# A change to a kernel

A Trainium2 kernel in raw Bass. Each change is traced through the code before it is run; then its result is given, and at the end why.

## The inputs

From the reference program:

~~~python
kernel_name = 'mk_flamingo_gated_d1_seqx_r4_4e9aef'
~~~

The reference program's inputs, by name, type and shape:

~~~text
x: float32 [8, 256, 256]
ctx_1024: float32 [8, 256, 256]
g_xattn: float32 [1]
g_ffn: float32 [1]
L0_xattn_Wq: float32 [256, 256]
L0_xattn_bq: float32 [256]
L0_xattn_Wk: float32 [256, 256]
L0_xattn_bk: float32 [256]
L0_xattn_Wv: float32 [256, 256]
L0_xattn_bv: float32 [256]
L0_xattn_Wo: float32 [256, 256]
L0_xattn_bo: float32 [256]
L0_ffn_cn_w1: float32 [256, 256]
L0_ffn_cn_b1: float32 [256]
L0_ffn_cn_w2: float32 [256, 128]
L0_ffn_cn_b2: float32 [128]
L0_ffn_cn_w3: float32 [128, 64]
L0_ffn_cn_b3: float32 [64]
L0_ffn_cn_w4: float32 [64, 1]
L0_ffn_cn_b4: float32 [1]
L0_ffn_gc_w1: float32 [256, 128]
L0_ffn_gc_b1: float32 [128]
L0_ffn_gc_w2: float32 [128, 64]
L0_ffn_gc_b2: float32 [64]
L0_ffn_gc_w3: float32 [64, 1]
L0_ffn_gc_b3: float32 [1]
L0_ffn_adaptive_range: float32 [1]
~~~

## The kernel

This version passes the check below. Parts that the changes do not touch are left out, as marked.

~~~python
import concourse.bass as bass
from concourse import mybir
from contextlib import ExitStack
FP32 = mybir.dt.float32
F32R = mybir.dt.float32r
ALU = mybir.AluOpType
ACT = mybir.ActivationFunctionType
AX = mybir.AxisListType
P = 128
B, S, D = 8, 256, 256
H = 16
DK = D // H
C = D // P
TC = S // P
# ... lines 15 to 21 left out
RING = 3
# ... lines 23 to 27 left out
TP = 2 * TC
# ... lines 29 to 31 left out
LAG = {"A": -1, "B": 1, "C": 2, "D": 3, "E": 4}
LAST = B + 1
TAIL = B + 2
class At:
    def __init__(self, base):
        self.base, self.u, self.ring = base, base % 2, base % RING
    def n(self):
        return self.base
    def back(self, n):
        return At(self.base - n)
    def count(self, per, more):
        return per * self.base + more
    def count_of_parity(self, per):
        return per * (self.base // 2 + 1)
    def count_stacked(self, o):
        uses = self.base // RING
        return STACKED * (uses + 1) + (16 * uses if o == 0 else 0)
class Step:
    def __init__(self, base):
        self.base = base
# ... lines 52 to 56 left out
def run_steps(step):
    for s in range(1, LAST + 1):
        step(Step(s))
def build(nc, x, ctx_in, g_xattn, g_ffn, wq, bq, wk, bk, wv, bv, wo, bo,
          w1, b1, w2, b2, w3, b3, w4, b4, gw1, gb1, gw2, gb2, gw3, gb3, arange, out):
    with ExitStack() as stack:
# ... lines 63 to 71 left out
        xr = place("xr", 0, [P, B, TC, D], FP32)
        mixed = place("mixed", 2, [P, PAIRS, TP, D], FP32)
        tw = place("tw", 4, [P, B, TC, D], FP32)
        rooms_at = -(-nc.sbuf_base // 32) * 32
        sb("rooms", [P, 10, 2 * D])
        room = lambda name, i, shape, dt: nc.alloc_sbuf_tensor_at(name, shape, dt, offset=rooms_at + i * 2 * D * 4)
        wkv_hi, wkv_lo = (room(f"wkv_{part}", 2 * i, [P, 2, C, D], F32R) for i, part in enumerate(("hi", "lo")))
        ct_hi, ct_lo = (room(f"ct_{part}", 4 + 2 * i, [P, 2, C, S], F32R) for i, part in enumerate(("hi", "lo")))
        wq_t = room("wq_t", 8, [P, C, D], FP32)
        x_t = room("x_t", 9, [P, C, S], FP32)
        uv_2 = room("uv_2", 0, [P, TP, 2 * D], FP32)
        uv_0 = [room(f"uv_0{k}", i, [P, 2 * D], FP32) for k, i in enumerate((4, 6, 8, 9))]
# ... lines 84 to 88 left out
        wo_hi, wo_lo = (sb(f"wo_{part}", [P, C, D], F32R) for part in ("hi", "lo"))
        w1_sb = sb("w1_sb", [P, C, D])
# ... lines 91 to 93 left out
        uv_hi = sb("uv_hi", [P, C, 2 * D], F32R)
        uv_lo = sb("uv_lo", [P, C, 2 * D], F32R)
# ... lines 96 to 101 left out
        bo_bc = sb("bo_bc", [P, D])
# ... lines 103 to 112 left out
        x_in = sb("x_in", [P, B, TC, D])
        c_in = sb("c_in", [P, 2, TC, D])
        xn = sb("xn", [P, TC, D])
# ... lines 116 to 129 left out
        o_n = sb("o_n", [P, TC, D])
        x_b = sb("x_b", [P, TC, D])
        x2n = sb("x2n", [P, TC, D])
        ot_hi, ot_lo = (sb(f"ot_{part}", [P, C, S], F32R) for part in ("hi", "lo"))
        rden = sb("rden", [P, TC, 2, 4])
        stats2 = sb("stats2", [P, TC, 6])
        var_eps2 = sb("var_eps2", [P, TC])
        x2 = sb("x2", [P, B, TC, D])
        w_raw = x2[:, 0:4, :, :]
# ... lines 139 to 146 left out
        uv = [[uv_0[k][:, :] for k in range(TP)],
              [c_in[:, 0, :, :].rearrange("p t d -> p (t d)"), c_in[:, 1, :, :].rearrange("p t d -> p (t d)"),
               xn[:, :, :].rearrange("p t d -> p (t d)"), o_t[:, 0, 0:2, :].rearrange("p g s -> p (g s)")],
              [uv_2[:, k, :] for k in range(TP)],
              [x_in[:, k, :, :].rearrange("p t d -> p (t d)") for k in range(TP)]]
# ... lines 152 to 165 left out
        bank = [stack.enter_context(nc.psum_tensor(f"bank{i}", [P, 512], FP32)) for i in range(8)]
        st_bank, s1_bank, pv_bank, misc = bank[0:2], bank[2:4], bank[4], bank[5:8]
        l1_bank, uv_bank, l2_bank, gl_bank, l3_bank, l4_bank = bank[0:2], bank[2:4], bank[4], bank[5], bank[6], bank[7]
        names = """ident_done half_neg_done params_in gates_in small_in bias_in w_tp_ready w_t_copied tanh_done
            prep_done gates_ready w4_zeroed ones_done v_zeroed v_ones aggr_done rstd_added rstd_done xn_done
            c_tp_ready ct_hi_done x_tp_ready x_t_copied
            k_ready k_hi_done k_lo_done q_ready q_hi_done q_lo_done v_ready v_done
            s1_ready s1_maxed max_hi_done max_parts_done max_tp_ready max_t_copied
            st_ready exp_done pv_done o_t_copied o_tp_ready rden_done o_normed o_nt_ready o_nt_copied
            xb_done y_ready x2_done aggr2_done rstd2_added rstd2_done x2n_done x2_tp_ready state_ready
            l1_ready g1_done l2_ready g2_done l3_ready g3_done l4_ready tanh_z_done coup_done
            x_hi_done x_parts_done uv_ready uv_done mixed_done xr_done tw_done gl_ready gl_done base_done signs_done
            w_lo_done ct_lo_done bv_repeated wo_bv_ready wo_bv_added out_scaled coefficients_done w1_split ot_lo_done""".split()
# ... lines 179 to 181 left out
        stacked = [[sem(f"stacked{u}{o}") for o in range(C)] for u in range(RING)]
# ... lines 183 to 191 left out
        part_scaled = sem("part_scaled")
        (ident_done, half_neg_done, params_in, gates_in, small_in, bias_in, w_tp_ready, w_t_copied, tanh_done,
         prep_done, gates_ready, w4_zeroed, ones_done, v_zeroed, v_ones, aggr_done, rstd_added, rstd_done, xn_done,
         c_tp_ready, ct_hi_done, x_tp_ready, x_t_copied,
         k_ready, k_hi_done, k_lo_done, q_ready, q_hi_done, q_lo_done, v_ready, v_done,
         s1_ready, s1_maxed, max_hi_done, max_parts_done, max_tp_ready, max_t_copied,
         st_ready, exp_done, pv_done, o_t_copied, o_tp_ready, rden_done, o_normed, o_nt_ready, o_nt_copied,
         xb_done, y_ready, x2_done, aggr2_done, rstd2_added, rstd2_done, x2n_done, x2_tp_ready,
         state_ready, l1_ready, g1_done, l2_ready, g2_done, l3_ready, g3_done, l4_ready, tanh_z_done, coup_done,
         x_hi_done, x_parts_done, uv_ready, uv_done, mixed_done, xr_done, tw_done, gl_ready, gl_done, base_done,
          signs_done, w_lo_done, ct_lo_done, bv_repeated, wo_bv_ready, wo_bv_added, out_scaled, coefficients_done, w1_split, ot_lo_done) = [sem_of[n] for n in names]
        FIRST_USES = [
            [],
            [("v", "B", v_done, 1, 1), ("c_t", "A", ct_lo_done, 1, 1), ("k", "A", k_lo_done, 2, 2)],
            [("x_t", "A", x_t_copied, 1, 1), ("max0", "B", max_t_copied, 2, 1), ("q", "A", q_lo_done, 2, 2)],
# ... lines 207 to 233 stand in the diff
            i = [u[0] for u in order].index(use)
            if turn is not None:
                pe.wait_ge(turn[0], turn[1])
# ... lines 237 to 243 stand in the diff
                    break
                pe.wait_ge(signal, at.count(per, more))
                break
            return bank_for(use, order_batch(st, use))
        def order_batch(st, use):
            return next(st.batch(u[1]) for order in USES for u in order if u[0] == use)
        def max_bank(at, use):
            return bank_for(use, at)
        def projected(at, use, c):
            return st_bank["qk".index(use)] if at.base == 0 and c == 1 else bank_for(use, at)
        def max_psum(b, j, i):
            return st_bank[i] if b.base == 0 and j % 2 else s1_bank[i]
        def uv_psum(n):
            return misc[1] if n < TP else uv_bank[n % 2]
        weight_bank = [pv_bank, misc[0], pv_bank, misc[0]]
        def flat(x):
            return x[:, :, :].rearrange("p c n -> p (c n)")
# ... lines 261 to 267 stand in the diff
        def factor(b, i, t):
            return coef[:, b // 2, i, b % 2, t:t + 1]
        block = stack.enter_context(nc.Block())
        @block.sync
        def _(sp):
            def load_x(at):
                sp.dma_start(x_in[:, at.n(), :, :],
                             x[at.n(), :, :].rearrange("(t p) d -> p t d", p=P)).then_inc(x_loaded[at.base], 16)
            def load_context(at):
                if at.base >= 2:
                    sp.wait_ge(c_tp_ready, at.back(2).count(1, 1))
                sp.dma_start(c_in[:, at.u, :, :],
                             ctx_in[at.n(), :, :].rearrange("(t p) d -> p t d", p=P)).then_inc(c_loaded[at.u], 16)
            def stack_part(at, stack, i, part, o):
                sp.dma_start(stack[at.ring][i:P:PARTS, o * HC // 2:(o + 1) * HC // 2, :].bitcast(FP32),
                             part[:, at.u, o, :].bitcast(FP32)).then_inc(stacked[at.ring][o], 16)
            def stack_queries(at, blocks):
                if 0 in blocks:
                    if at.base < RING:
                        sp.wait_ge(q_zeroed[at.ring], HC if at.ring else 1)
                    else:
                        sp.wait_ge(st_ready, at.back(RING).count(16, 16))
                        sp.wait_ge(zeros_done, 1)
                        sp.dma_start(q_st[at.ring][MAX_ROWS[0]:P:GROUP_ROWS, :, :].bitcast(FP32), zeros[:, :].unsqueeze(1).to_broadcast([2, HC, S])).then_inc(stacked[at.ring][0], 16)
# ... lines 292 to 295 left out
                sp.wait_ge(q_lo_done, at.count(2, 1 + blocks[-1]))
                for o in blocks:
                    stack_part(at, q_st, 1, q_lo, o)
            def stack_keys(at, blocks):
                if at.base < RING:
                    sp.wait_ge(k_ones[at.ring], HC if at.ring else 1)
# ... lines 302 to 306 left out
                sp.wait_ge(k_lo_done, at.count(2, 1 + blocks[-1]))
                for o in blocks:
                    stack_part(at, k_st, 2, k_lo, o)
            def store_max(at, half):
                if at.base == B - 2 and half == 0:
                    return
                sp.wait_ge(max_t_copied, at.count(2, half + 1))
                for i in range(2):
                    sp.dma_start(q_st[at.ring][MAX_ROWS[i]:P:GROUP_ROWS, half * (HC // 2):(half + 1) * (HC // 2), :].bitcast(FP32),
# ... lines 316 to 366 left out
            for b in (0, 1, 3, 2):
                for t in range(TC):
                    sp.wait_ge(finished[b][t], 1)
                sp.dma_start(out[b, :, :].rearrange("(t p) d -> p t d", p=P), x2[:, b, :, :]).then_inc(stored, 16)
            for b, t in ((5, 0), (4, 0), (5, 1), (4, 1), (6, 0), (6, 1), (7, 1)):
                sp.wait_ge(finished[b][t], 1)
                sp.dma_start(out[b, t * P:(t + 1) * P, :], x2[:, b, t, :]).then_inc(stored, 16)
            sp.wait_ge(stored, 16 * 12)
        @block.gpsimd
        def _(pool):
# ... lines 377 to 414 left out
            def load_ffn():
                load_small(((b1_sb[:, 0:1], b1[0:P].rearrange("(p a) -> p a", a=1)),
                            (b1_sb[:, 1:2], b1[P:D].rearrange("(p a) -> p a", a=1)),
# ... lines 418 to 441 left out
            def residual(d):
                pool.wait_ge(gates_ready, 1)
                if d.base >= 1:
                    pool.wait_ge(x2_done, d.count(1, 0))
# ... lines 446 to 449 left out
            def normalize_output(d):
# ... lines 451 to 453 left out
                for t in range(TC):
                    last = nc.gpsimd.tensor_scalar(x2n[:, t, :], x2[:, d.n(), t, :], mean_all[:, d.n(), t:t + 1],
                                                   rstd_all[:, d.n(), t:t + 1], ALU.subtract, ALU.mult)
                last.then_inc(x2n_done, 1)
            Q = D // 4
            def unfold(b):
                pool.wait_ge(rstd2_done, b + 1)
                for t in range(TC):
                    last = nc.gpsimd.tensor_scalar(xr[:, b, t, :], x2[:, b, t, :], mean_all[:, b, t:t + 1],
# ... lines 463 to 469 left out
            def step(st):
                a, d = st.batch("A"), st.batch("D")
                if d:
                    residual(d)
                if st.base == LAST:
                    pool.wait_ge(st_ready, 16 * (B - 1))
                    unfold(0)
                if st.base == 1:
                    input_scale(At(2))
                    normalize_input(At(2))
                    low_second(0, o_n, q_hi, q_lo, q_lo_done)
                    low_second(1, x_b, k_hi, k_lo, k_lo_done)
# ... lines 482 to 510 left out
            nc.gpsimd.tensor_scalar(x2[:, b, t, :], x2[:, b, t, :], factor(b, 0, t), factor(b, 1, t), ALU.mult, ALU.add
# ... lines 512 to 514 left out
            nc.gpsimd.tensor_tensor(x2[:, b, t, :], x2[:, b, t, :], tw[:, b, t, :], ALU.add).then_inc(finished[b][t], 1)
        @block.tensor
        def _(pe):
            pe.wait_ge(ident_done, 2)
            def transpose_weight(i, psum):
# ... lines 520 to 526 left out
                for ci in range(C):
                    for co in range(C):
                        last = nc.tensor.transpose(psum[:, ci * D + co * P:ci * D + (co + 1) * P],
# ... lines 530 to 552 left out
            def project_row(psum, pairs, ready, t):
                product(psum[:, t * D:(t + 1) * D], [(src[:, t * P:(t + 1) * P], w) for src, w in pairs]).then_inc(ready, 1)
            def project_rows(psum, pairs, ready):
                for t in range(TC):
                    last = product(psum[:, t * D:(t + 1) * D], [(src[:, t * P:(t + 1) * P], w) for src, w in pairs])
                last.then_inc(ready, 1)
            def max_product(b, j, i, t):
                psum = max_psum(b, j, i)
                rows = slice(i * GROUP_ROWS, (i + 1) * GROUP_ROWS - 1)
                return nc.tensor.matmul(psum[:, t * S:(t + 1) * S],
                                        q_st[b.ring][rows, j, t * P:(t + 1) * P], k_st[b.ring][rows, j, :],
                                        start=True, stop=True)
            def exp_product(c, j, e, i):
                g, t = j // 2, j % 2
                rows = slice(e * GROUP_ROWS, (e + 1) * GROUP_ROWS)
                return nc.tensor.matmul(st_bank[e][:, i * S:(i + 1) * S],
                                        k_st[c.ring][rows, 2 * g + i, t * P:(t + 1) * P], q_st[c.ring][rows, 2 * g + i, :],
                                        start=True, stop=True)
            def max_bank_free(b, j, n):
# ... lines 572 to 575 left out
                elif j == 1:
                    pe.wait_ge(q_lo_done, 2)
                    pe.wait_ge(k_lo_done, 2)
# ... lines 579 to 583 left out
            def scores(b, c, j):
                if b and j % 4 == 0:
                    pe.wait_ge(stacked[b.ring][j // 4], b.count_stacked(j // 4))
# ... lines 587 to 610 left out
            def times_values(c, j):
                g, t = j // 2, j % 2
                pe.wait_ge(exp_done, c.count(16, 2 * j + 2))
                if j == 0:
                    pe.wait_ge(v_done, c.count(1, 1))
                if j == 0 and c.base == 0:
                    pe.wait_ge(max_t_copied, 2)
# ... lines 618 to 627 left out
            def transpose_max(st, at, half, use):
                pe.wait_ge(max_parts_done, at.count(2, half + 1))
                psum = max_bank(at, use)
                if use == "max0" or at.base > 0:
                    free_bank(pe, st, use)
                nc.tensor.transpose(psum[0:2 * HC * TC, 0:P],
                                    max_parts[:, half, :, :, :, :].bitcast(FP32).rearrange("p a c h t -> p (a c h t)"),
                                    ident[:, :]).then_inc(max_tp_ready, 1)
            def transpose_outputs(st, d, half):
                pe.wait_ge(o_t_copied, d.count(2, half + 1))
                psum = free_bank(pe, st, "o_a" if half == 0 else "o_b")
# ... lines 639 to 643 left out
            def products(p, k):
                n = TP * p + k
                if k == 0:
                    pe.wait_ge(x_parts_done, 2 * (p + 1))
                if n == 0:
                    pe.wait_ge(w1_split, 8)
                    pe.wait_ge(x_t_copied, B)
                elif n < TP:
                    pe.wait_ge(uv_done, n)
                elif n == TP:
                    pe.wait_ge(s1_maxed, 16 * B)
                elif n >= TP + 2:
                    pe.wait_ge(uv_done, n - 1)
                i = 0
                for x_part, w_part in ((x_hi, uv_hi), (x_hi, uv_lo), (x_lo, uv_hi)):
                    for ci in range(C):
                        last = nc.tensor.matmul(uv_psum(n)[:, :], x_part[p % 2][ci][:, k // TC, k % TC * P:(k % TC + 1) * P],
                                                w_part[:, ci, :], start=(i == 0), stop=(i == 3 * C - 1))
                        i += 1
                last.then_inc(uv_ready, 1)
            def layer1(n):
                p = n % PAIRS
                if n < PAIRS:
                    pe.wait_ge(uv_done, TP * (p + 1))
# ... lines 668 to 675 left out
                for co in range(C):
                    for k in range(TP):
# ... lines 678 to 688 left out
            def layer3(n):
                pe.wait_ge(g2_done, n + 1)
                if n == 0:
                    pe.wait_ge(state_ready, 2 * (B - 1))
# ... lines 693 to 698 left out
            def layer4(n):
                pe.wait_ge(g3_done, n + 1)
                if n == 0:
                    pe.wait_ge(x2_done, B - 1)
# ... lines 703 to 708 left out
            def output_bias():
                pe.wait_ge(bv_repeated, C)
                pe.wait_ge(w_lo_done, 3)
                product(misc[0][:, 0:D], [(x2n[:, ci, 0:P], part[:, ci, :].bitcast(FP32)) for part in (wo_hi, wo_lo) for ci in range(C)]
                        ).then_inc(wo_bv_ready, 1)
            def transpose_context(st, a):
                pe.wait_ge(c_loaded[a.u], a.count_of_parity(16))
                transposes(free_bank(pe, st, "c_t"), c_in[:, a.u, :, :], c_tp_ready)
            def transpose_x(st, a):
                pe.wait_ge(xn_done, a.count(1, 1))
                transposes(free_bank(pe, st, "x_t"), xn, x_tp_ready)
            def project_k(st, a, blocks=range(C)):
                pe.wait_ge(ct_lo_done, a.count(1, 1))
# ... lines 722 to 727 left out
            def project_v(st, b, t):
                if b.base == 0:
                    pe.wait_ge(w_t_copied, 2)
                    pe.wait_ge(w_lo_done, 2)
                psum = free_bank(pe, st, "v") if t == 0 else bank_for("v", b)
                project_row(psum, times_kv((ct_hi[:, b.u, :, :], ct_lo[:, b.u, :, :]), 1), v_ready, t)
            def transpose_normed(st, d):
                pe.wait_ge(o_normed, d.count(2, 2))
                transposes(free_bank(pe, st, "o_nt"), o_n, o_nt_ready)
            def project_y(st, d):
                pe.wait_ge(ot_lo_done, d.count(1, 1))
                project_rows(free_bank(pe, st, "y"), times_o((ot_hi, ot_lo)), y_ready)
            def transpose_state(st, e):
                pe.wait_ge(x2n_done, e.count(1, 1))
                transposes(free_bank(pe, st, "x2_t"), x2n, x2_tp_ready)
            def step(st):
                a, b, c, d, e = (st.batch(x) for x in STAGES)
                for j in range(8):
                    scores(b, c, j)
                    if j == 0 and d:
                        times_value_pair(d, 4)
                        times_value_pair(d, 6)
                    if j == 4 and c:
                        times_value_pair(c, 0)
                        times_value_pair(c, 2)
                    if j == 6 and st.base == LAST:
                        times_value_pair(c, 4)
                    if j == 1:
                        if c:
# ... lines 757 to 787 stand in the diff
                        if j == 1:
                            project_q(Step(0), At(1))
                        if j == 2:
                            project_k(Step(0), At(1))
                        if j == 3:
                            transpose_x(st, a)
                        if j == 4:
                            project_v(st, b, 0)
                            project_v(st, b, 1)
                            transpose_max(st, b, 0, "max0")
                        if j == 5:
                            transpose_context(st, a)
                        if j == 6:
# ... lines 801 to 808 stand in the diff
                        products(2, j - 6)
            for _ in range(WARM):
                nc.tensor.transpose(misc[1][:, 0:P], ident[:, :], ident[:, :])
            transpose_weight(0, weight_bank[0])
            transpose_weight(1, weight_bank[1])
            transpose_context(Step(-1), At(0))
            transpose_x(Step(-1), At(0))
            pe.wait_ge(wq_copied, 1)
            pe.wait_ge(w_t_copied, 1)
            pe.wait_ge(w_lo_done, 1)
            for o in range(C):
                project_q(Step(-1), At(0), (o,))
                project_k(Step(-1), At(0), (o,))
            transpose_weight(2, weight_bank[2])
# ... lines 823 to 826 left out
            tail, last = Step(TAIL), At(B - 1)
# ... lines 828 to 830 left out
            products(2, 2)
# ... lines 832 to 840 left out
            products(2, 3)
# ... lines 842 to 844 left out
            pe.wait_ge(x2_done, B)
            transposes(misc[0], x2n, x2_tp_ready)
            layer2(2)
            pe.wait_ge(state_ready, 2 * B)
# ... lines 849 to 852 left out
            products(3, 0)
            pe.wait_ge(gl_done, 1)
            nc.tensor.matmul(gl_bank[0:64, 64:64 + B], gw2_sb[:, :], gh1[:, :], start=True, stop=True).then_inc(gl_ready, 1)
            products(3, 1)
            pe.wait_ge(gl_done, 2)
            nc.tensor.matmul(gl_bank[:, 128:128 + B], gw3_rep[:, :], gh2[:, :], start=True, stop=True).then_inc(gl_ready, 1)
            products(3, 2)
            products(3, 3)
# ... lines 861 to 876 left out
        def _(act):
# ... lines 878 to 884 left out
            def split_hi(p):
                act.wait_ge(state_ready, 2 * (2 * p + 2))
                if p < 2:
                    for last in (B - 3, B - 2, B - 1):
                        for o in range(C):
                            act.wait_ge(stacked[last % RING][o], At(last).count_stacked(o))
                else:
                    act.wait_ge(uv_ready, TP * (p - 1))
                for ci in range(C):
                    nc.scalar.copy(x_hi[p % 2][ci], state[:, 2 * p:2 * p + 2, ci, :]).then_inc(x_hi_done, 1)
            def copy_uv(p, k):
                act.wait_ge(uv_ready, TP * p + k + 1)
                nc.scalar.copy(uv[p][k], uv_psum(TP * p + k)[:, :]).then_inc(uv_done, 1)
            def project_hi(at, i, dst, ready, done, use, blocks):
                if at.base == 0 and i == 0:
                    act.wait_ge(bias_in, 16 * 6)
                for c in blocks:
                    act.wait_ge(ready, at.count(2, blocks[-1] + 1))
                    nc.scalar.activation(dst[:, at.u, c, :], projected(at, use, c)[:, c * S:(c + 1) * S], ACT.Identity,
# ... lines 904 to 921 left out
            def scale_residual(i):
                b, t = SCALED_BY_ACT[i]
                act.wait_ge(coefficients_done, b // 2 + 1)
                nc.scalar.activation(x2[:, b, t, :], x2[:, b, t, :], ACT.Identity, bias=factor(b, 1, t),
# ... lines 926 to 931 left out
            def copy_context(a):
                act.wait_ge(c_tp_ready, a.count(1, 1))
                nc.scalar.copy(ct_hi[:, a.u, :, :].rearrange("p c s -> p (c s)"), bank_for("c_t", a)[:, :]).then_inc(ct_hi_done, 1)
            def copy_x_t(a):
                act.wait_ge(x_tp_ready, a.count(1, 1))
                nc.scalar.copy(x_t[:, :, :].rearrange("p c s -> p (c s)"), bank_for("x_t", a)[:, :]).then_inc(x_t_copied, 1)
            def split_q(a, blocks=range(C)):
                project_hi(a, 0, q_hi, q_ready, q_hi_done, "q", blocks)
            def stack_first_keys():
                act.wait_ge(k_ones[0], 1)
                act.wait_ge(k_hi_done, 1)
                for i in range(2):
                    act.dma_start(k_st[0][i:P:PARTS, 0:HC // 2, :].bitcast(FP32),
                                  k_hi[:, 0, 0, :].bitcast(FP32)).then_inc(stacked[0][0], 16)
            def copy_full(i, dst, psum):
                for c in range(C):
# ... lines 948 to 953 stand in the diff
                if at.base >= 1:
                    act.wait_ge(max_stored[half], at.count(MAX_STORED, 0))
                nc.scalar.copy(max_t[half][:, :], max_bank(at, use)[0:2 * HC * TC, 0:P]).then_inc(max_t_copied, 1)
                if at.base == B - 2 and half == 0:
                    act.wait_ge(max_t_copied, at.count(2, 1))
                    for i in range(2):
                        act.dma_start(q_st[at.ring][MAX_ROWS[i]:P:GROUP_ROWS, 0:HC // 2, :].bitcast(FP32),
                                      max_t[0][i * HC * TC:(i + 1) * HC * TC, :].bitcast(FP32)).then_inc(max_stored[0], 16)
            def copy_outputs(at, half):
                act.wait_ge(pv_done, at.count(8, 4 * half + 4))
                nc.scalar.copy(o_t[:, at.u, 2 * half:2 * half + 2, :].rearrange("p g s -> p (g s)"), pv_bank[:, :]).then_inc(o_t_copied, 1)
            def copy_normed(d):
                act.wait_ge(o_nt_ready, d.count(1, 1))
                nc.scalar.copy(flat(ot_hi), misc[0][:, :]).then_inc(o_nt_copied, 1)
            def copy_values(b):
                act.wait_ge(v_ready, b.count(2, 2))
                if b.base == 0:
                    act.wait_ge(v_ones, 1)
                nc.scalar.copy(v_sl[:, b.u, :, :, 0:DK], bank_for("v", b)[:, :].rearrange("p (t h e) -> p t h e", t=TC, e=DK)
                               ).then_inc(v_done, 1)
            def copy_state(e, psum):
                act.wait_ge(x2_tp_ready, e.count(1, 1))
                for ci in range(C):
                    nc.scalar.activation(state[:, e.n(), ci, :], psum[:, ci * S:(ci + 1) * S], ACT.Identity,
                                         accum_out=sums[:, ci, e.n():e.n() + 1]).then_inc(state_ready, 1)
            def step(st):
                a, b, c, d, e = (st.batch(x) for x in STAGES)
                for j in range(8):
                    if c:
                        for i in range(2):
                            act.wait_ge(st_ready, c.count(16, 2 * j + i + 1))
                            if i == 0 and c.base > 0:
                                act.wait_ge(pv_done, c.count(8, j - 7))
                            e_row = 1 - i
                            nc.scalar.activation(probs[:, j, 2 * e_row:2 * e_row + 2, :].rearrange("p i s -> p (i s)"),
                                                 st_bank[e_row][:, :], ACT.Exp, scale=DK ** -0.5).then_inc(exp_done, 1)
                    if j == 0:
                        if d:
                            copy_outputs(d, 1)
# ... lines 993 to 1020 stand in the diff
                            copy_full(0, o_n, bank_for("q", At(1)))
                        if j == 2:
                            split_k(At(1))
                            copy_full(1, x_b, bank_for("k", At(1)))
                        if j == 3:
                            copy_x_t(a)
                        if j == 4:
                            copy_values(b)
                            copy_max(b, 0, "max0")
                        if j == 5:
                            copy_context(a)
                        if j == 6:
                            split_q(a)
                        if j == 7:
# ... lines 1035 to 1041 stand in the diff
                        if j in SECOND_PRODUCTS:
                            copy_uv(1, SECOND_PRODUCTS.index(j))
                        if j == 5:
                            split_hi(2)
                        if j >= 6:
                            copy_uv(2, j - 6)
                if st.base == 2:
                    act.wait_ge(gates_in, 16 * 6)
                    nc.scalar.activation(tanh_g[:, :], scal[:, 0:2], ACT.Tanh).then_inc(tanh_done, 1)
            copy_weight(0, weight_bank[0])
            copy_context(At(0))
            copy_x_t(At(0))
            split_q(At(0), (0,))
            split_k(At(0), (0,))
            stack_first_keys()
# ... lines 1057 to 1059 left out
            copy_context(At(1))
# ... lines 1061 to 1067 left out
            copy_state(At(B - 2), bank_for("x2_t", At(B - 2)))
            copy_uv(2, 2)
# ... lines 1070 to 1076 left out
            copy_uv(2, 3)
            tanh_z(1)
            gelu1(2)
            copy_state(last, misc[0])
            split_hi(3)
# ... lines 1082 to 1084 left out
            copy_uv(3, 0)
            act.wait_ge(gl_ready, 2)
            nc.scalar.activation(gh2[:, :], gl_bank[0:64, 64:64 + B], ACT.Gelu, bias=gb2_sb[:, :]).then_inc(gl_done, 1)
            copy_uv(3, 1)
            act.wait_ge(gl_ready, 3)
            nc.scalar.activation(gz[:, :], gl_bank[:, 128:128 + B], ACT.Tanh, bias=half_b[:, 1:2], scale=0.5).then_inc(gl_done, 1)
            copy_uv(3, 2)
            copy_uv(3, 3)
# ... lines 1093 to 1113 left out
            act.dma_start(out[B - 1, 0:P, :], x2[:, B - 1, 0, :]).then_inc(stored, 16)
        @block.vector
        def _(dve):
# ... lines 1117 to 1126 left out
            def split_normed(d):
                low_part(flat(ot_lo), misc[0][:, :], flat(ot_hi), o_nt_copied, d.count(1, 1), ot_lo_done)
# ... lines 1129 to 1131 left out
            def add_output_bias():
                dve.wait_ge(wo_bv_ready, 1)
                dve.wait_ge(gates_in, 16 * 6)
                nc.vector.tensor_tensor(bo_bc[:, :], bo_bc[:, :], misc[0][:, 0:D], ALU.add).then_inc(wo_bv_added, 1)
            def prepare_gates():
                dve.wait_ge(tanh_done, 1)
                dve.wait_ge(wo_bv_added, 1)
# ... lines 1139 to 1150 left out
            def split_w1(j):
                if j == 0:
                    dve.wait_ge(params_in, 16 * 5)
                    dve.wait_ge(signs_done, 1)
                moved, ci = divmod(j % 4, C)
                cols = slice(moved * D, (moved + 1) * D)
                factor = (sign[:, 1 - ci:2 - ci] if moved else ones[:, 0:1])
                w1_rows = w1_sb[:, 1 - ci if moved else ci, :]
                if j < 4:
                    nc.vector.tensor_scalar(uv_hi[:, ci, cols], w1_rows, factor, None, ALU.mult).then_inc(w1_split, 1)
                else:
                    dve.wait_ge(w1_split, 4)
                    nc.vector.scalar_tensor_tensor(uv_lo[:, ci, cols], w1_rows, factor,
                                                   uv_hi[:, ci, cols].bitcast(FP32), ALU.mult, ALU.subtract
                                                   ).then_inc(w1_split, 1)
# ... lines 1166 to 1179 left out
                nc.vector.tensor_tensor(lo, nm, hi.bitcast(FP32), ALU.subtract).then_inc(max_parts_done, 1)
            def input_statistics(n):
                dve.wait_ge(x_loaded[n.base], 16)
                if n.base == 2:
                    dve.wait_ge(aggr_done, n.count(2, 0))
                for t in range(TC):
                    nc.vector.bn_stats(stats[:, t, :], x_in[:, n.n(), t, :])
                if n.base >= 1:
                    dve.wait_ge(xn_done, n.count(1, 0))
                dve.drain()
                for t in range(TC):
                    nc.vector.bn_aggr(mean_var[:, t, :], stats[:, t, :]).then_inc(aggr_done, 1)
            def residual_sum(d):
                dve.wait_ge(y_ready, d.count(1, 1))
                dve.wait_ge(xb_done, d.count(2, 2))
# ... lines 1195 to 1204 stand in the diff
            def project_lo(at, i, hi, lo, hi_done, done, use, blocks):
                for c in blocks:
                    dve.wait_ge(hi_done, at.count(2, blocks[-1] + 1))
                    nc.vector.scalar_tensor_tensor(lo[:, at.u, c, :], projected(at, use, c)[:, c * S:(c + 1) * S], bqk[:, i, c:c + 1],
                                                   hi[:, at.u, c, :].bitcast(FP32), ALU.add, ALU.subtract).then_inc(done, 1)
            def norm_outputs(d, half):
                dve.wait_ge(o_tp_ready, d.count(2, half + 1))
                src = misc[0][:, :].rearrange("p (t h e) -> p t h e", t=TC, e=SLOT)
                rd = rden[:, :, :, :].rearrange("p t g i -> p t (g i)")
                nc.vector.reciprocal(rd, src[:, :, :, DK]).then_inc(rden_done, 1)
                dve.wait_ge(rden_done, d.count(2, half + 1))
                if half == 0 and d.base >= 1:
                    dve.wait_ge(o_nt_ready, d.count(1, 0))
                nc.vector.tensor_tensor(o_n[:, :, half * P:(half + 1) * P].rearrange("p t (h e) -> p t h e", e=DK),
                                        src[:, :, :, 0:DK], rd.unsqueeze(3).to_broadcast([P, TC, HC, DK]),
                                        ALU.mult).then_inc(o_normed, 1)
            def split_lo(p):
                for ci in range(C):
                    dve.wait_ge(x_hi_done, 2 * p + ci + 1)
                    nc.vector.tensor_tensor(x_lo[p % 2][ci], state[:, 2 * p:2 * p + 2, ci, :],
                                            x_hi[p % 2][ci].bitcast(FP32), ALU.subtract).then_inc(x_parts_done, 1)
            def split_context(a):
                low_part(flat(ct_lo[:, a.u, :, :]), bank_for("c_t", a)[:, :], flat(ct_hi[:, a.u, :, :]), ct_hi_done, a.count(1, 1), ct_lo_done)
# ... lines 1228 to 1235 left out
            def low_q(a, blocks=range(C)):
                project_lo(a, 0, q_hi, q_lo, q_hi_done, q_lo_done, "q", blocks)
            def low_k(a, blocks=range(C)):
                project_lo(a, 1, k_hi, k_lo, k_hi_done, k_lo_done, "k", blocks)
            def step(st):
                a, b, c, d, e = (st.batch(x) for x in STAGES)
                for j in range(8):
# ... lines 1243 to 1249 left out
                        low_q(At(st.base))
                    if st.base == 1:
                        if j == 0:
                            split_context(At(1))
                        if j == 5:
                            input_statistics(At(3))
                        if j == 6:
                            split_context(a)
                    if st.base == 2 and j == 0:
                        dve.wait_ge(k_lo_done, 4)
                        low_k(At(2))
                    if st.base == 2 and j == 4:
                        output_weight_lo()
                    if st.base == 2 and j == 5:
                        add_output_bias()
# ... lines 1265 to 1271 stand in the diff
                            norm_outputs(d, 1)
                        if a and st.base > 1:
                            split_context(a)
                    if j == 4 and d:
                        split_normed(d)
                    if j == 5 and a and st.base > 1:
# ... lines 1278 to 1293 stand in the diff
                        split_lo(2)
                if st.base == 2:
                    prepare_gates()
                if st.base == 3:
                    prepare_ffn()
            input_statistics(At(0))
            normalize_input(At(0))
            weight_lo(0)
            copy_query_weight()
            split_context(At(0))
            input_statistics(At(1))
            for o in range(C):
                low_q(At(0), (o,))
                low_k(At(0), (o,))
# ... lines 1308 to 1314 left out
            output_statistics(last)
            dve.wait_ge(rstd2_done, B)
            dve.wait_ge(x2_tp_ready, B - 1)
            for t in range(TC):
                ins = nc.vector.tensor_scalar(x2n[:, t, :], x2[:, B - 1, t, :], mean_all[:, B - 1, t:t + 1],
                                              rstd_all[:, B - 1, t:t + 1], ALU.subtract, ALU.mult)
            ins.then_inc(x2n_done, 1)
            split_lo(PAIRS - 1)
# ... lines 1323 to 1327 left out
            def scale_tiles(tiles):
                for b, t in tiles:
                    nc.vector.tensor_scalar(x2[:, b, t, :], x2[:, b, t, :], factor(b, 0, t), factor(b, 1, t), ALU.mult, ALU.add)
                dve.drain()
            def finish_tiles(tiles):
                for b, t in tiles:
                    if (b, t) in SCALED_BY_ACT:
                        dve.wait_ge(out_scaled, SCALED_BY_ACT.index((b, t)) + 1)
                    nc.vector.scalar_tensor_tensor(x2[:, b, t, :], tw[:, b, t, :], factor(b, 2, t),
                                                   x2[:, b, t, :], ALU.mult, ALU.add).then_inc(finished[b][t], 1)
# ... lines 1338 to 1349 left out
            u_of = lambda p, k: uv[p][k][:, 0:D]
            v_of = lambda p, k: uv[p][k][:, D:2 * D]
            column = lambda x, k: x[:, k // TC, k % TC:k % TC + 1]
            def turn_v(p):
                for k in range(TP):
                    nc.vector.scalar_tensor_tensor(v_of(p, k), u_of(p, k), column(minus_c1[:, p, :, :], k), v_of(p, k),
                                                   ALU.mult, ALU.add)
            for n in range(UNITS):
# ... lines 1358 to 1363 left out
                if cycle < CYCLES - 1:
                    for k in range(TP):
# ... lines 1366 to 1399 left out
def kernel(**inputs):
# ... lines 1401 to 1410 left out
    args.append(nc.dram_tensor("out_0_dram", (B, S, D), _mybir.dt.float32, kind="ExternalOutput").ap())
# ... lines 1412 to 1414 left out
~~~

## The check

Each version is built for the chip and then run in the instruction-level simulator with its race detector on. The run must end, and the outputs must be finite and agree with the reference within bounds. A version can fail by a data race, a semaphore race, a deadlock, NaN or inf, wrong values, a read of memory that it has not written, or a refusal by the build. The simulator fills memory that was never written with NaN and refuses most reads of bytes that still belong to an earlier tile.

## Change 1, to the kernel above

~~~diff
--- before.py
+++ after.py
@@ -207,27 +207,28 @@
         ]
         USES = [
             [("max1", "C", max_t_copied, 2, 2), ("o_b", "D", o_normed, 2, 2), ("o_nt", "D", ot_lo_done, 1, 1),
-             ("max0", "B", max_t_copied, 2, 1), ("o_a", "C", o_normed, 2, 1)],
+             ("x2_t", "E", state_ready, 2, 2), ("o_a", "C", o_normed, 2, 1)],
             [("c_t", "A", ct_lo_done, 1, 1), ("k", "A", k_lo_done, 2, 2), ("x_t", "A", x_t_copied, 1, 1)],
-            [("v", "B", v_done, 1, 1), ("x2_t", "E", state_ready, 2, 2), ("y", "D", x2_done, 1, 1), ("q", "A", q_lo_done, 2, 2)],
+            [("v", "B", v_done, 1, 1), ("max0", "B", max_t_copied, 2, 1), ("y", "D", x2_done, 1, 1), ("q", "A", q_lo_done, 2, 2)],
         ]
-        TURNS = {(2, "c_t"): (k_lo_done, 2 * 3), (2, "v"): (q_lo_done, 2 * 3), (2, "max0"): (v_done, 2),
-                 (2, "q"): (max_t_copied, 3), (2, "o_a"): (wo_bv_added, 1), (TAIL, "x2_t"): (uv_done, TP), (TAIL, "y"): (ot_lo_done, B)}
+        TURNS = {(2, "c_t"): (q_lo_done, 2 * 3), (2, "v"): (k_lo_done, 2 * 3), (2, "k"): (v_done, 2), (2, "max0"): (ct_lo_done, 4),
+                 (2, "q"): (max_t_copied, 3), (2, "o_a"): (wo_bv_added, 1), (LAST, "x2_t"): (x2_done, B - 2),
+                 (LAST, "y"): (state_ready, 2 * (B - 2)), (TAIL, "x2_t"): (uv_done, TP), (TAIL, "y"): (ot_lo_done, B)}
         def bank_for(use, at):
             n = at.base
             if use == "max1":
                 return pv_bank if n == 0 else misc[0]
-            if use == "max0":
-                return misc[2] if n < 2 else misc[0]
             if use == "x_t":
                 return misc[2] if n < 3 else misc[1]
             if use == "v":
-                return misc[1] if n == 0 else misc[2]
+                return misc[1] if n < 2 else misc[2]
+            if use == "c_t":
+                return misc[2] if n == 3 else misc[1]
             if use == "y":
                 return misc[2] if n < B - 1 else misc[0]
             if use == "x2_t":
-                return misc[2] if n < B - 2 else misc[1]
-            return {"o_a": misc[0], "o_b": misc[0], "o_nt": misc[0], "c_t": misc[1], "k": misc[1], "q": misc[2]}[use]
+                return misc[0] if n < B - 3 else misc[2] if n == B - 3 else misc[1]
+            return {"o_a": misc[0], "o_b": misc[0], "o_nt": misc[0], "k": misc[1], "q": misc[2], "max0": misc[2]}[use]
         def free_bank(pe, st, use):
             turn = TURNS.get((st.base, use))
             m, order = next((m, order) for m, order in enumerate(FIRST_USES if st.base < 2 else USES) if any(u[0] == use for u in order))
@@ -237,7 +238,7 @@
             for back in range(1, 3 * len(order) if turn is None else 0):
                 name, stage, signal, per, more = order[(i - back) % len(order)]
                 at = Step(st.base + (i - back) // len(order)).batch(stage)
-                if at is None or name == "max1" and at.base == 0:
+                if at is None or name == "max1" and at.base == 0 or name == "x2_t" and at.base >= B - 3:
                     continue
                 if at.base == 1 and name in "qk":
                     pe.wait_ge(full_done["qk".index(name)], C)
@@ -261,7 +262,7 @@
         def weight_columns(part, w):
             return part[:, w // 2, :, :].rearrange("p c n -> p (c n)")
         W_ORDER = (1, 0, 2, 3)
-        FIRST_PRODUCTS = (2, 3, 6, 7)
+        FIRST_PRODUCTS = (3, 6, 7)
         SECOND_PRODUCTS = (1, 2, 3, 5)
         SCALED_BY_ACT = ((2, 0), (2, 1), (5, 0), (5, 1), (4, 1), (6, 0), (6, 1), (7, 0), (7, 1))
         ON_POOL = (4, 0)
@@ -757,31 +758,34 @@
                             transpose_max(st, c, 1, "max1")
                         if b and st.base > 1:
                             project_v(st, b, 0)
-                            project_v(st, b, 1)
                         if a and st.base > 1:
                             transpose_context(st, a)
                     if j == 2:
+                        if b and st.base > 1:
+                            project_v(st, b, 1)
                         if d:
                             transpose_outputs(st, d, 1)
-                        if e:
+                        if st.base == LAST:
                             transpose_state(st, e)
                     if j == 3:
                         if d:
                             transpose_normed(st, d)
                         if a and st.base > 1:
                             project_k(st, a)
+                    if j == 4 and b and st.base > 1:
+                        transpose_max(st, b, 0, "max0")
                     if j == 5:
-                        if b and st.base > 1:
-                            transpose_max(st, b, 0, "max0")
+                        if e and st.base < LAST:
+                            transpose_state(st, e)
                         if d:
                             project_y(st, d)
                         if st.base == 2:
                             output_bias()
                     if j == 6:
+                        if a and st.base > 1:
+                            transpose_x(st, a)
                         if c:
                             transpose_outputs(st, c, 0)
-                        if a and st.base > 1:
-                            transpose_x(st, a)
                     if j == 7 and a and st.base > 1:
                         project_q(st, a)
                     if st.base == 1:
@@ -801,8 +805,10 @@
                             project_q(st, a)
                         if j == 7:
                             project_k(st, a)
+                    if st.base == B - 1 and j == 7:
+                        products(0, 0)
                     if st.base == B and j in FIRST_PRODUCTS:
-                        products(0, FIRST_PRODUCTS.index(j))
+                        products(0, 1 + FIRST_PRODUCTS.index(j))
                     if st.base == LAST and j in SECOND_PRODUCTS:
                         products(1, SECOND_PRODUCTS.index(j))
                     if st.base == LAST and j >= 6:
@@ -948,6 +954,8 @@
                     nc.scalar.activation(dst[:, c, :], psum[:, c * S:(c + 1) * S], ACT.Identity,
                                          bias=bqk[:, i, c:c + 1]).then_inc(full_done[i], 1)
             def split_k(a, blocks=range(C)):
+                if a.base >= 3:
+                    act.wait_ge(stacked[a.back(2).ring][1], a.back(2).count_stacked(1))
                 project_hi(a, 1, k_hi, k_ready, k_hi_done, "k", blocks)
             def copy_max(at, half, use):
                 act.wait_ge(max_tp_ready, at.count(2, half + 1))
@@ -993,28 +1001,35 @@
                     if j == 1:
                         if c:
                             copy_max(c, 1, "max1")
+                    if j == 2:
+                        if b and st.base > 1:
+                            act.wait_ge(v_ready, b.count(2, 2))
+                        if a and st.base > 1:
+                            copy_context(a)
                         if b and st.base > 1:
                             copy_values(b)
-                    if j == 2 and a and st.base > 1:
-                        copy_context(a)
+                        if st.base == LAST:
+                            copy_state(e, bank_for("x2_t", e))
                     if j == 3:
                         if d:
                             copy_normed(d)
                         if a and st.base > 1:
                             split_k(a)
                     if j == 4:
-                        if e:
-                            copy_state(e, bank_for("x2_t", e))
                         if c:
                             copy_outputs(c, 0)
-                    if j == 5 and b and st.base > 1:
-                        copy_max(b, 0, "max0")
+                        if b and st.base > 1:
+                            copy_max(b, 0, "max0")
+                    if j == 5 and e and st.base < LAST:
+                        copy_state(e, bank_for("x2_t", e))
                     if j == 6 and a and st.base > 1:
                         copy_x_t(a)
                     if j == 7 and a and st.base > 1:
                         split_q(a)
+                    if j == 6 and st.base == B - 1:
+                        split_hi(0)
                     if j == 7 and st.base == B - 1:
-                        split_hi(0)
+                        copy_uv(0, 0)
                     if st.base == 1:
                         if j == 1:
                             split_q(At(1))
@@ -1035,7 +1050,7 @@
                             split_k(a)
                     if st.base == B:
                         if j in FIRST_PRODUCTS:
-                            copy_uv(0, FIRST_PRODUCTS.index(j))
+                            copy_uv(0, 1 + FIRST_PRODUCTS.index(j))
                         if j == 5:
                             split_hi(1)
                     if st.base == LAST:
@@ -1195,10 +1210,10 @@
                 nc.vector.scalar_tensor_tensor(x2[:, d.n(), :, :].rearrange("p t d -> p (t d)"),
                                                bank_for("y", d)[:, :], tanh_g[:, 0:1], x_b[:, :, :].rearrange("p t d -> p (t d)"),
                                                ALU.mult, ALU.add).then_inc(x2_done, 1)
+            def output_statistics(d):
                 dve.wait_ge(x2_done, d.count(1, 1))
-                nc.vector.bn_stats(stats2[:, 0, :], x2[:, d.n(), 0, :])
-            def output_statistics(d):
-                nc.vector.bn_stats(stats2[:, 1, :], x2[:, d.n(), 1, :])
+                for t in range(TC):
+                    nc.vector.bn_stats(stats2[:, t, :], x2[:, d.n(), t, :])
                 dve.drain()
                 for t in range(TC):
                     nc.vector.bn_aggr(mean_var_all[:, d.n(), t, :], stats2[:, t, :]).then_inc(aggr2_done, 1)
@@ -1265,7 +1280,7 @@
                     if j == 1 and st.base == 2:
                         dve.wait_ge(q_lo_done, 4)
                         low_q(At(st.base))
-                    if j == 1 and 1 < st.base and st.base + 2 < B:
+                    if j == (3 if st.base == 2 else 1) and 1 < st.base and st.base + 2 < B:
                         input_statistics(At(st.base + 2))
                     if j == 2:
                         if d:
@@ -1278,16 +1293,17 @@
                         low_k(a)
                     if j == 6 and d:
                         residual_sum(d)
+                    if st.base == B - 1 and j == 7:
+                        split_lo(0)
                     if j == 7 and d:
                         output_statistics(d)
                     if j == 7 and c:
                         norm_outputs(c, 0)
                     if st.base == 2 and j == 7:
                         prepare_signs()
-                    if 3 <= st.base <= 6 and j in (1, 3):
-                        split_w1(2 * (st.base - 3) + j // 2)
-                    if st.base == B and j == 0:
-                        split_lo(0)
+                    if 3 <= st.base <= 6 and j == 3:
+                        split_w1(2 * (st.base - 3))
+                        split_w1(2 * (st.base - 3) + 1)
                     if st.base == B and j == 5:
                         split_lo(1)
                     if st.base == LAST and j == 5:
~~~

### Trace

1. The diff in order.
 - USES/TURNS/bank_for: `max0` moves to misc[2] always. `x2_t` moves to misc[0] (n<5), misc[2] (n=5) or misc[1] (n=6). `v` is in misc[1] for n<2, and `c_t` is in misc[2] for n=3. Turns are new or altered.
 - free_bank: skips `x2_t` for base>=5.
 - FIRST_PRODUCTS: three entries; products(0,0) and copy_uv(0,0) go to step 7.
 - PE step: v is split over j=1 and 2, max0 is at j=4, transpose_state at j=5 (j=2 at LAST), and transpose_x comes before o_a.
 - split_k: new wait on `stacked`.
 - ACT step: v_ready wait, copy_context before copy_values, copy_max and copy_state moved, split_hi(0) at j=6.
 - DVE: bn_stats for tile 0 moves into output_statistics; input_statistics, split_lo(0) and split_w1 move.

2. Stage numbers. The calls at steps 1 and LAST give a=s+1, b=s-1, c=s-2, d=s-3, e=s-4, each None outside 0..7.

3. Step 1 uses FIRST_USES, which is untouched. Its banks must still match: v(0) misc[1], c_t(2) misc[1], k(2) misc[1], x_t(2) misc[2], max0(0) misc[2], q(2) misc[2]. All of these are unchanged by the new bank_for.

4. Step 2 (a=3, b=1, c=0).
 - v(1) is in misc[1], last used by k(2). The turn `k_lo_done` 6 is met by `low_k(At(2))` at DVE j=0.
 - c_t(3) is in misc[2], last used by q(2). The turn `q_lo_done` 6 is met by low_q(2) at DVE j=1, which needs nothing from PE past scores j=1.
 - k(3) is in misc[1] after v(1). `v_done` 2 comes from copy_values(1), ACT j=2.
 - max0(1) is in misc[2] after c_t(3). `ct_lo_done` 4 comes from split_context(3), DVE j=2.
 - q(3) is in misc[2] after max0(1): `max_t_copied` is 2 at j=1 and 3 at j=4, so the turn of 3 fits.
 - x_t(3) is in misc[1] after k(3): free_bank gives k_lo_done 8, from low_k(3) at j=5.
 - o_a(0) waits wo_bv_added; output_bias and add_output_bias keep j=5.

5. Step 3 (a=4, b=2, c=1, d=0).
 - misc[2]: v(2) waits q_lo_done 8 (DVE step 3, j=0); max0(2) waits v_done 3; y(0) waits max_t_copied 5 (ACT j=4); q(4) waits x2_done 1 (DVE j=6).
 - misc[1]: c_t(4) waits x_t_copied 4, k(4) waits ct_lo_done 5, x_t(4) waits k_lo_done 10.
 - misc[0]: max1(1) waits o_normed 1, o_b(0) waits max_t_copied 4, o_nt(0) waits o_normed 2. For o_a(1), E is None, so the search falls back to o_nt: ot_lo_done 1. Each signal comes earlier in program order.

6. Step 4 onward has e. x2_t(0) at j=5 waits ot_lo_done 2 (split_normed, DVE j=4). o_a(2) at j=6 waits state_ready 2, from copy_state at ACT j=5. Later transposition of x2n cannot block the pool: the next normalized output needs the statistics of DVE j=7 anyway.

7. Last trips. Step 8: v(7) skips q (A is None) and waits x2_done 5. At LAST (c=7, d=6, e=5), x2_t(5) is in misc[2], last held by y(5); its turn x2_done 6 covers that. y(6) then waits state_ready 12, which copy_state(5) at ACT j=2 completes. o_a(7) skips x2_t and waits ot_lo_done 7. TAIL x2_t(6) is in misc[1] after `uv_done` 4. misc[2] as l4_bank waits x2_done 7, which covers y(6).

8. Does copy_context(a) overwrite ct_hi that v(b) still reads? a.u equals b.u, and the second half of v now issues at j=2. ACT has `act.wait_ge(v_ready, b.count(2, 2))` first, and each project_row increments once, so both halves are done. split_context writes ct_lo only after ct_hi_done, hence also after. The two halves of v are closed groups in disjoint columns; the second start clears only written-bits, not data, as the Trainium skill's PSUM page states.

9. v_sl: copy_values(b) overwrites the slot of batch d. times_value_pair(d,4) and (d,6) are at PE j=0, before v at j=1 and 2. The Trainium skill's TensorE page says matmuls complete in program order, so v_ready covers them.

10. k_hi: split_k(a) overwrites what the stack DMA of batch a-2=b reads. For o=0, PE waited `stacked` at scores(b,0) before k_ready. For o=1 the new wait names a.back(2), with the same count that PE uses at j=4. Can ACT j=3 waiting there deadlock? The stack of b needs low_q(b), done in step s-1 (for b=1 in step 1, by the pool), and the SP must issue it ahead of max(b) anyway, since max0(b) follows scores(b,4), which waits on it. Max half 1 of b-1 is copied at ACT j=1. No cycle shows. k_lo follows k_hi_done; q_hi is written after scores(b,4).

11. max0 at j=4 waits max_parts_done. The lines that place the DVE production are left out, but step 1 already transposes at j=4 with generic DVE code. copy_max(b,0) waits max_stored for b-1, issued in an earlier step. For batch 6 ACT issues its own DMA into the `MAX_ROWS` rows of heads 0 to 3, after its `max_tp_ready` wait, which covers the max products of those heads.

12. split_hi(0), step 7, j=6: state_ready 4 dates from step 5; stacked for batches 5, 6, 7 needs low_q(7) at DVE step 7, j=0, and st_ready of batch 4. Nothing needs ACT j>=6. split_lo(0) at DVE j=7 waits x_hi_done; PE products(0,0) at j=7 waits x_parts_done 2, w1_split 8 (steps 3 to 6 make 2 each) and x_t_copied 8 (step 6). DVE reaches split_lo after its own s1 work, whose scores PE issues before products. No cycle. The aliases of x_hi and x_lo are in left-out lines; the stacked wait precedes both writes, as before.

13. copy_uv(0,0) writes room 4 = ct_hi[:,0], last batch 6. Its readers on PE, project_k(6) and project_v(6), precede products(0,0), and uv_ready 1 orders the copy.

14. split_hi(1) wants state_ready 8, with e=3 copied in step 7. split_hi(2) wants 12, from LAST j=2. Both hold.

15. DVE moves. output_statistics waits x2_done itself, then both bn_stats, then drain, then bn_aggr. input_statistics(4) at step 2, j=3 is used by transpose_x(4) in step 3. split_w1 calls 0..7 keep their order, and the second half waits w1_split 4.

16. Weighing. The riskiest new accesses are the early ct_hi overwrite, closed by the v_ready wait, and k_hi, closed by the new stacked wait. The bank rotation, including the step 2 and LAST turns, closes at every count traced. What remains is hidden in omitted SP and alias lines. The forecast is a pass.

Verdict before the run: it passes the check (chance of passing: 83 in 100).

### Result

The version passed the check.

## Why change 1 passed

A near version failed with a data race:

~~~text
RaceCondition: Single-core race (core 0)
WRITE(ct_hi_60) without proper synchronization with prior op READ(ct_hi_60) which is PE instruction #189, but this WRITE is only synchronized with PE instructions through #186.
Prior Instruction I-910 :  PE Matmult out=[dt.float32@bank6_set+256:[[512, 128], [1, 256]]] in=[dt.float32r@wkv_lo_59_set+512:[[1024, 128], [1, 256]], dt.float32r@ct_hi_60_set+640:[[1024, 128], [1, 128]]] start_tensor_calc=False stop_tensor_calc=False tile_size=(128, 128) tile_position=(0, 0) 
[cut]
~~~

From that version to this one:

~~~diff
--- before.py
+++ after.py
@@ -762,8 +762,8 @@
                             transpose_context(st, a)
                     if j == 2:
+                        if b and st.base > 1:
+                            project_v(st, b, 1)
                         if d:
                             transpose_outputs(st, d, 1)
-                        if b and st.base > 1:
-                            project_v(st, b, 1)
                         if st.base == LAST:
                             transpose_state(st, e)
@@ -955,4 +955,6 @@
                                          bias=bqk[:, i, c:c + 1]).then_inc(full_done[i], 1)
             def split_k(a, blocks=range(C)):
+                if a.base >= 3:
+                    act.wait_ge(stacked[a.back(2).ring][1], a.back(2).count_stacked(1))
                 project_hi(a, 1, k_hi, k_ready, k_hi_done, "k", blocks)
             def copy_max(at, half, use):
@@ -1001,4 +1003,6 @@
                             copy_max(c, 1, "max1")
                     if j == 2:
+                        if b and st.base > 1:
+                            act.wait_ge(v_ready, b.count(2, 2))
                         if a and st.base > 1:
                             copy_context(a)
~~~

The riskiest place is the `ct_hi` slot. At step 2, a=3 and b=1 share `u` = 1. `copy_context(a)` overwrites the slot while PE still has `project_v(st, b, 1)` to run, which now issues at j=2, after `transpose_context(st, a)` at j=1. The copy's own wait, `act.wait_ge(c_tp_ready, a.count(1, 1))`, covers PE only as far as those transposes. In hunk 3, `act.wait_ge(v_ready, b.count(2, 2))` asks for 4 at b=1, and both halves must have finished.

The near version lacked that wait. Its message names the read: output at `bank6` plus 256, which is `misc[1]`, second half; `ct_hi_60_set+640` is slot 1 (512) plus t=1 (128); the other operand is `wkv_lo`. That fits `project_v` of batch 1, t=1: PE #189, with the write ordered only through #186. The writing instruction is cut; `copy_context(At(3))` is likely.

Before the change both halves of v preceded `transpose_context` on PE, so `c_tp_ready` covered them, matmuls completing in program order (TensorE page). The deciding rule comes from code and message: a semaphore wait orders PE reads only up to the instruction that raised it.

On a chip. No chip run of this version is shown, and a pass in the simulator leaves that open.

The trace in hindsight. The forecast was right. Step 8 decided it: it asked whether `copy_context(a)` overwrites what v(b) still reads, and closed that with the `v_ready` wait, the line the near version lacked. Step 9 leans on the unprinted body of `times_value_pair`, step 11 on the unprinted production of the max parts, and step 12 on unprinted aliases of `x_hi` and `x_lo`. The pass settles these doubts for the simulator. The near version also lacked the `split_k` wait of step 10 (hunk 2), but its message names only `ct_hi`, so no run shown tells whether that wait is needed.

To carry over. When half of a producer's matmuls moves behind the transpose whose semaphore guarded an overwrite of their operand, check that the overwriting engine now waits, itself or through another engine's signal, on a semaphore raised by the last of those matmuls or a later one.
